# A change to a kernel

A Trainium2 kernel in Tile for eight cores. Each change is traced through the code before it is run; then its result is given, and at the end why.

## The inputs

From the reference program:

~~~python
kernel_name = 'mk_early_fusion_d1_tok_img768_r4_f88055'
~~~

The reference program's inputs, by name, type and shape, before any split over the cores:

~~~text
x: bfloat16 [8, 3, 64, 64]
txt: bfloat16 [8, 512, 192]
L0_tok_W: bfloat16 [192, 768]
L0_attn_ln1_w: bfloat16 [192]
L0_attn_ln1_b: bfloat16 [192]
L0_attn_ln2_w: bfloat16 [192]
L0_attn_ln2_b: bfloat16 [192]
L0_attn_decay: bfloat16 [192]
L0_attn_first: bfloat16 [192]
L0_attn_Wk_a: bfloat16 [192, 192]
L0_attn_Wv_a: bfloat16 [192, 192]
L0_attn_Wr_a: bfloat16 [192, 192]
L0_attn_Wo_a: bfloat16 [192, 192]
L0_attn_Wk_f: bfloat16 [768, 192]
L0_attn_Wv_f: bfloat16 [192, 768]
L0_attn_Wr_f: bfloat16 [192, 192]
L0_ffn_w1: bfloat16 [768, 192]
L0_ffn_b1: bfloat16 [768]
L0_ffn_alpha_w1: bfloat16 [768]
L0_ffn_alpha_a1: bfloat16 [192]
L0_ffn_w2: bfloat16 [192, 768]
L0_ffn_b2: bfloat16 [192]
L0_ffn_alpha_w2: bfloat16 [192]
L0_ffn_alpha_a2: bfloat16 [768]
~~~

## The kernel

This version passes the check below.

~~~python
import ml_dtypes
import numpy as np
import concourse.bass as bass
from concourse import mybir
ACT = mybir.ActivationFunctionType
ALU = mybir.AluOpType
AX = mybir.AxisListType
F32 = mybir.dt.float32
BF = mybir.dt.bfloat16
F16 = mybir.dt.float16
PSUM = bass.MemoryType.PSUM
T = 528
IMG = 16
EPS = 1e-5
MAG = 192.0
LN_SHIFT = 2.0 ** -20
def input_shard_spec():
    ax = ("core_a", "core_b", "hbm")
    return {"x": (ax, None, None, None), "txt": (ax, None, None)}
def _dct_kron():
    n = np.arange(16, dtype=np.float64)
    d = 2.0 * np.cos(np.pi * (2.0 * n[None, :] + 1.0) * n[:, None] / 32.0)
    return np.kron(d, d).T.astype(np.float32).copy()
def kernel(tc, ins, outs):
    nc = tc.nc
    out = outs[0]
    V, G, A, PE, SP = nc.vector, nc.gpsimd, nc.scalar, nc.tensor, nc.sync
    kron_c = nc.inline_tensor(_dct_kron().astype(ml_dtypes.bfloat16), name="kron_c")
    eye_c = nc.inline_tensor(np.eye(128).astype(ml_dtypes.bfloat16), name="eye_c")
    nosync = mybir.DependencyInfo(mybir.DependencyClass.NoSync, mybir.DependencyReason.DATA)
    def after(later, *earlier):
        for e in earlier:
            tc.add_manual_dep(later.ins, e.ins.name, nosync, reason="engine order")
    with (
        tc.tile_pool(name="const", bufs=1) as cp,
        tc.tile_pool(name="work", bufs=1) as wp,
        tc.tile_pool(name="rot", bufs=2) as rp,
        tc.tile_pool(name="mm", bufs=7, space=PSUM) as mp,
    ):
        def bank(dt=F32):
            return mp.tile([128, 512 if dt == F32 else 1024], dt, name="bk", tag="bk")
        ET = mybir.EngineType
        manual = tc.manual_schedule(engines={ET.PE, ET.DVE, ET.Activation, ET.Pool, ET.SP})
        manual.__enter__()
        A.preload_act_table_set("exp_and_others")
        prmA = wp.tile([128, 256], BF, name="prmA")
        prmB = wp.tile([128, 256], BF, name="prmB")
        prmC = wp.tile([128, 128], BF, name="prmC")
        xtok = wp.tile([4, 3, 4, 256], BF, name="xtok")
        h0 = wp.tile([128, 3, 192], BF, name="h0")
        h1 = wp.tile([128, 2, 192], BF, name="h1")
        htxt = [h0, h1]
        neghalf = cp.tile([128, 4], F32, name="neghalf")
        msk = cp.tile([128, 2], F32, name="msk")
        V.memset(neghalf[:], -0.5)
        V.memset(prmA[:], 0.0)
        V.memset(prmC[:], 0.0)
        V.memset(prmB[:], 0.0)
        V.memset(h0[:, 2, :], 0.0)
        V.memset(msk[0:64, :], 0.0)
        V.memset(msk[64:128, 0:1], 1.0)
        V.memset(msk[64:128, 1:2], -MAG)
        V.memset(msk[0:1, 1:2], 1.0)
        ident = cp.tile([128, 128], BF, name="ident")
        kron = cp.tile([128, 2, 256], BF, name="kron")
        junk = mp.tile([128, 512], F32, name="junk", bufs=1)
        def keep_warm(n):
            for _ in range(n):
                PE.matmul(junk[:], lhsT=ident[:], rhs=kron[:].rearrange("p b k -> p (b k)"), start=True, stop=True)
        txt = ins["txt"][0]
        for c in range(2):
            SP.dma_start(
                htxt[c][:, 0:2, :],
                txt[256 * c:256 * c + 256, :].rearrange("(p j) f -> p j f", j=2),
            )
        SP.dma_start(ident[:], eye_c[:])
        def nat(name, key):
            t = wp.tile([96, 2, 192], BF, name=name)
            SP.dma_start(t[:], ins[key][:, :].rearrange("(j p) c -> p j c", p=96))
            return t
        def row(eng, dst, key):
            eng.dma_start(dst, ins[key][:].rearrange("(o f) -> o f", o=1))
        for ch in range(3):
            SP.dma_start(
                xtok[:, ch].rearrange("w h (n m) -> w (h n) m", m=16),
                ins["x"][0, ch].rearrange("q (w m) -> w q m", m=16),
            )
        wk_n = nat("wk_n", "L0_attn_Wk_a")
        wv_n = nat("wv_n", "L0_attn_Wv_a")
        SP.dma_start(kron[:], kron_c[:].rearrange("(b p) k -> p b k", p=128))
        wtT = cp.tile([128, 6, 192], BF, name="wtT")
        SP.dma_start_transpose(wtT[:], ins["L0_tok_W"][:, :])
        wr_n = nat("wr_n", "L0_attn_Wr_a")
        w1n = wp.tile([128, 6, 192], BF, name="w1n")
        SP.dma_start(w1n[:], ins["L0_ffn_w1"][:, :].rearrange("(j p) c -> p j c", p=128))
        w2n = wp.tile([96, 2, 768], BF, name="w2n")
        SP.dma_start(w2n[:], ins["L0_ffn_w2"][:, :].rearrange("(j p) c -> p j c", p=96))
        wo_n = nat("wo_n", "L0_attn_Wo_a")
        wrf_n = nat("wrf_n", "L0_attn_Wr_f")
        wkfT = cp.tile([128, 2, 768], BF, name="wkfT")
        for b in range(2):
            SP.dma_start_transpose(wkfT[:, b:b + 1, :], ins["L0_attn_Wk_f"][:, 64 * b:64 * b + 128])
        wvfT = cp.tile([128, 6, 192], BF, name="wvfT")
        SP.dma_start_transpose(wvfT[:], ins["L0_attn_Wv_f"][:, :])
        row(G, prmA[0:1, 0:192], "L0_attn_ln1_w")
        row(G, prmA[1:2, 0:192], "L0_attn_ln1_b")
        row(G, prmA[2:3, 0:192], "L0_attn_decay")
        row(G, prmA[3:4, 0:192], "L0_attn_first")
        mv = wp.tile([128, 5, 2], F32, name="mv")
        veps = wp.tile([128, 10], F32, name="veps")
        sz = wp.tile([128, 5], F32, name="sz")
        rs1 = wp.tile([128, 5], F32, name="rs1")
        z = [wp.tile([128, 3, 192], BF, name="z0"), wp.tile([128, 2, 192], BF, name="z1")]
        x0 = [wp.tile([128, 3, 192], F32, name="x00"), wp.tile([128, 2, 192], F32, name="x01")]
        tiles = [(0, 0), (0, 1), (1, 0), (1, 1), (0, 2)]
        def ln_stats(lo, hi):
            sts = []
            for i in range(lo, hi):
                c, j = tiles[i]
                st = rp.tile([128, 6], F32, name="st1", bufs=5)
                V.bn_stats(st[:], htxt[c][:, j, :])
                sts.append(st)
            for i in range(lo, hi):
                V.bn_aggr(mv[:, i, :], sts[i - lo][:])
            V.tensor_scalar(veps[:, lo:hi], mv[:, lo:hi, 1], 1.0 + EPS, EPS * EPS, ALU.mult, ALU.add)
            G.tensor_tensor(sz[:, lo:hi], veps[:, lo:hi], neghalf[:, 0:hi - lo], ALU.pow)
        def ln_apply(lo, hi):
            for i in range(lo, hi):
                c, j = tiles[i]
                V.tensor_scalar(z[c][:, j, :], htxt[c][:, j, :], mv[:, i, 0:1], sz[:, i:i + 1], ALU.subtract, ALU.mult)
        def x0_pool(lo, hi):
            V.tensor_scalar(veps[:, 5 + lo:5 + hi], mv[:, lo:hi, 1], EPS, None, ALU.add)
            G.tensor_tensor(rs1[:, lo:hi], veps[:, 5 + lo:5 + hi], neghalf[:, 0:hi - lo], ALU.pow)
            for i in range(lo, hi):
                c, j = tiles[i]
                G.tensor_scalar(x0[c][:, j, :], htxt[c][:, j, :], mv[:, i, 0:1], rs1[:, i:i + 1], ALU.subtract, ALU.mult)
        ln_stats(0, 2)
        ln_stats(2, 4)
        for i, key in enumerate(("L0_ffn_alpha_a2", "L0_ffn_alpha_w1")):
            G.dma_start(prmC[6 * i:6 * i + 6, :], ins[key][:].rearrange("(j p) -> j p", p=128))
        row(G, prmB[0:1, 0:192], "L0_ffn_alpha_a1")
        row(G, prmB[1:2, 0:192], "L0_attn_ln2_w")
        row(G, prmB[2:3, 0:192], "L0_attn_ln2_b")
        row(G, prmB[3:4, 0:192], "L0_ffn_alpha_w2")
        px = bank(BF)
        for ch in range(3):
            for h in range(4):
                for b in range(2):
                    o = 32 * ch + 16 * b + 4 * h
                    PE.transpose(px[:, o:o + 4], xtok[:, ch, h, 128 * b:128 * b + 128], ident[0:4, 0:4])
        xT = wp.tile([128, 3, 2, 16], BF, name="xT")
        A.copy(xT[:].rearrange("p c b t -> p (c b t)"), px[:, 0:96])
        def wtrans(name, n, dup=False):
            ps = bank(BF)
            for b in range(2):
                for j in range(2):
                    PE.transpose(ps[:, 192 * b + 96 * j:192 * b + 96 * j + 96], n[:, j, 64 * b:64 * b + 128], ident[0:96, 0:96])
            src = ps[:, 0:384].rearrange("p (b f) -> p b f", b=2)
            t = cp.tile([128, 2, 256 if dup else 192], BF, name=name)
            A.copy(t[:, :, 0:192], src)
            if dup:
                A.copy(t[:, :, 192:256], src[:, :, 128:192])
            return t
        wkT = wtrans("wkT", wk_n, True)
        wvT = wtrans("wvT", wv_n)
        ln_apply(0, 2)
        def ptrans(prm, nr):
            V.tensor_copy(prm[0:nr, 192:256], prm[0:nr, 128:192])
            ps = bank(BF)
            for b in range(3):
                PE.transpose(ps[:, 4 * b:4 * b + 4], prm[:, 64 * b:64 * b + 128], ident[:, 0:4])
            return ps
        hT = wp.tile([128, 2, T], BF, name="hT")
        def z_T(c):
            pzs = []
            for b in range(2):
                pz = bank(BF)
                for j in range(2):
                    PE.transpose(pz[:, 128 * j:128 * j + 128], z[c][:, j, 64 * b:64 * b + 128], ident[:])
                pzs.append(pz)
            return pzs
        def hT_evac(c, pzs):
            for b in range(2):
                dst = hT[:, b, IMG + 256 * c:IMG + 256 * c + 256].rearrange("q (p j) -> q j p", j=2)
                src = pzs[b][:, 0:256].rearrange("q (j p) -> q j p", j=2)
                if b == 0:
                    V.tensor_scalar(dst, src, ln1w[b], ln1b[b], ALU.mult, ALU.add)
                else:
                    A.activation(dst, src, ACT.Identity, scale=ln1w[b], bias=ln1b[b])
        psA = ptrans(prmA, 4)
        pz0 = z_T(0)
        ln_apply(2, 4)
        pA_ = cp.tile([128, 3, 4], F32, name="pA_")
        V.tensor_copy(pA_[:].rearrange("p a b -> p (a b)"), psA[:, 0:12])
        V.memset(pA_[0:64, 1, 0:2], 0.0)
        ln1w = [pA_[:, b, 0:1] for b in range(2)]
        ln1b = [pA_[:, b, 1:2] for b in range(2)]
        hT_evac(0, pz0)
        pz1 = z_T(1)
        hT_evac(1, pz1)
        eud = cp.tile([128, 2, 2], F32, name="eud")
        A.activation(eud[:, 0, :], pA_[:, 0, 2:4], ACT.Exp, scale=1.0 / T)
        A.activation(eud[:, 1, :], pA_[:, 2, 2:4], ACT.Exp, scale=1.0 / T)
        edec = [eud[:, b, 0:1] for b in range(2)]
        eu = [eud[:, b, 1:2] for b in range(2)]
        yI = wp.tile([128, 256], BF, name="yI")
        V.memset(yI[:], 0.0)
        def proj(wT, c0, lo, hi, ps=None):
            ps = bank()[:, 0:hi - lo] if ps is None else ps
            for b in range(2):
                PE.matmul(ps, lhsT=wT[:, b, c0:c0 + 128], rhs=hT[:, b, lo:hi], start=(b == 0), stop=(b == 1))
            return ps
        eA = wp.tile([128, T], BF, name="eA")
        pA = wp.tile([128, T], BF, name="pA")
        mB = wp.tile([128, T], BF, name="mB")
        eB = wp.tile([128, T], BF, name="eB")
        tx = slice(IMG, T)
        im = slice(0, IMG)
        srcs = (eA, pA, mB)
        fwd = [wp.tile([128, T + 2], BF, name=f"fw{s}") for s in range(3)]
        bwd = [wp.tile([128, T + 2], BF, name=f"bw{s}") for s in range(3)]
        def scan_b(s, lo, hi, init):
            V.tensor_tensor_scan(
                bwd[s][:, lo:hi][:, ::-1], edec[s // 2].to_broadcast([128, hi - lo]),
                srcs[s][:, lo:hi][:, ::-1], init, ALU.mult, ALU.add)
        def scan_f(s, lo, hi, init):
            V.tensor_tensor_scan(
                fwd[s][:, lo + 1:hi + 1], edec[s // 2].to_broadcast([128, hi - lo]),
                srcs[s][:, lo:hi], init, ALU.mult, ALU.add)
        py = bank()
        for bo in range(2):
            for bi in range(2):
                PE.matmul(
                    py[:, 48 * bo:48 * bo + 48], lhsT=kron[:, bi, 128 * bo:128 * bo + 128],
                    rhs=xT[:, :, bi, :], start=(bi == 0), stop=(bi == 1))
        kA = proj(wkT, 0, IMG, T)
        A.copy(yI[:, 0:96], py[:, 0:96])
        A.activation(eA[:, tx], kA, ACT.Exp)
        vA = proj(wvT, 0, IMG, T)
        ph = bank()
        for j in range(6):
            o = 48 * (j % 2) + 16 * (j // 2)
            PE.matmul(ph[:, 0:192], lhsT=yI[:, o:o + 128], rhs=wtT[:, j, :], start=(j == 0), stop=(j == 5))
        kB = proj(wkT, 128, IMG, T)
        A.copy(h0[0:16, 2, :], ph[0:16, 0:192])
        A.activation(eB[64:128, tx], kB[64:128], ACT.Exp)
        A.activation(mB[0:64, tx], kB[0:64], ACT.Exp)
        vB = proj(wvT, 64, IMG, T)
        wrT = wtrans("wrT", wr_n)
        diag = [cp.tile([128, 128], BF, name=f"diag{b}") for b in range(2)]
        for b in range(2):
            V.tensor_scalar(diag[b][:], ident[:], eu[b], None, ALU.mult)
        scan_b(0, IMG, T, 0.0)
        V.tensor_tensor(pA[:, tx], vA, eA[:, tx], ALU.mult)
        ln_stats(4, 5)
        scan_b(1, IMG, T, 0.0)
        for s in range(3):
            G.memset(fwd[s][:, 0:1], 0.0)
            G.memset(bwd[s][:, T:T + 1], 0.0)
        sel = cp.tile([128, 2, 128], F32, name="sel")
        G.memset(sel[:], 1.0)
        G.memset(sel[:, 0, :], 0.0)
        G.memset(sel[0:1, 0, :], 1.0)
        yT = wp.tile([128, 2, T], BF, name="yT")
        G.memset(yT[0:64, 1, :], 0.0)
        m192 = cp.tile([128, 128], BF, name="m192")
        G.memset(m192[:], -MAG)
        th = wp.tile([128, 2, T], BF, name="th")
        rps = proj(wrT, 0, IMG, T)
        A.activation(th[:, 0, tx], rps, ACT.Tanh, scale=0.5)
        keep_warm(2)
        ln_apply(4, 5)
        V.tensor_tensor(mB[64:128, tx], vB[64:128], eB[64:128, tx], ALU.mult)
        x0_pool(0, 2)
        x0_pool(2, 4)
        x0_pool(4, 5)
        pz = bank(BF)
        for b in range(2):
            PE.transpose(pz[:, 16 * b:16 * b + 16], z[0][:, 2, 64 * b:64 * b + 128], ident[:, 0:16])
        for b in range(2):
            V.tensor_scalar(hT[:, b, im], pz[:, 16 * b:16 * b + 16], ln1w[b], ln1b[b], ALU.mult, ALU.add)
        scan_b(2, IMG, T, 0.0)
        keep_warm(2)
        pi = bank()
        for q, (wT, c0) in enumerate(((wkT, 0), (wkT, 128), (wvT, 0), (wvT, 64))):
            proj(wT, c0, 0, IMG, pi[:, 16 * q:16 * q + 16])
        pir = bank()
        for b in range(2):
            proj(wrT, 64 * b, 0, IMG, pir[:, 16 * b:16 * b + 16])
        A.activation(eA[:, im], pi[:, 0:16], ACT.Exp)
        A.activation(eB[64:128, im], pi[64:128, 16:32], ACT.Exp)
        A.activation(mB[0:64, im], pi[0:64, 16:32], ACT.Exp)
        rps = proj(wrT, 64, IMG, T)
        A.activation(th[:, 0, im], pir[:, 0:16], ACT.Tanh, scale=0.5)
        A.activation(th[:, 1, tx], rps, ACT.Tanh, scale=0.5)
        A.activation(th[:, 1, im], pir[:, 16:32], ACT.Tanh, scale=0.5)
        A.preload_act_table_set("natural_log_exp_and_others")
        psB = ptrans(prmB, 4)
        PE.transpose(psB[:, 16:20], prmB[:, 96:224], ident[:, 0:4])
        PE.transpose(psB[:, 32:44], prmC[:], ident[:, 0:12])
        keep_warm(6)
        V.tensor_tensor(pA[:, im], pi[:, 32:48], eA[:, im], ALU.mult)
        V.tensor_tensor(mB[64:128, im], pi[64:128, 48:64], eB[64:128, im], ALU.mult)
        w1d = nc.dram_tensor("w1d", [768, 192], BF)
        w2d = nc.dram_tensor("w2d", [192, 768], BF)
        w1T = cp.tile([128, 2, 768], BF, name="w1T")
        w2T = cp.tile([128, 6, 192], BF, name="w2T")
        b2bc = cp.tile([128, 192], BF, name="b2bc")
        SP.dma_start(b2bc[:], ins["L0_ffn_b2"][:].rearrange("(o f) -> o f", o=1).broadcast_to([128, 192]))
        def quant_w1():
            for j in range(6):
                V.tensor_scalar(w1n[:, j, :], w1n[:, j, :], raw1[:, j:j + 1], MAG, ALU.mult, ALU.add)
            V.tensor_scalar(w1n[:], w1n[:], MAG - 8.0, MAG + 7.0, ALU.max, ALU.min)
            V.tensor_scalar(w1n[:], w1n[:], MAG, None, ALU.subtract)
            SP.dma_start(w1d[:, :].rearrange("(j p) c -> p j c", p=128), w1n[:])
            for b in range(2):
                SP.dma_start_transpose(w1T[:, b:b + 1, :], w1d[:, 64 * b:64 * b + 128])
            row(SP, w1T[0:1, 1, :], "L0_ffn_b1")
        def quant_w2():
            for j in range(2):
                V.tensor_scalar(w2n[:, j, :], w2n[:, j, :], raw2[:, j:j + 1], MAG, ALU.mult, ALU.add)
            aw2a = cp.tile([96, 2], F32, name="aw2a")
            V.tensor_scalar(aw2a[:], aw2[:], amean[0:96, 1:2], None, ALU.mult)
            V.tensor_scalar(w2n[:], w2n[:], MAG - 8.0, MAG + 7.0, ALU.max, ALU.min)
            for j in range(2):
                V.tensor_scalar(w2n[:, j, :], w2n[:, j, :], MAG, aw2a[:, j:j + 1], ALU.subtract, ALU.mult)
            SP.dma_start(w2d[:, :].rearrange("(j p) c -> p j c", p=96), w2n[:])
            SP.dma_start_transpose(w2T[:], w2d[:, :])
        pB_ = cp.tile([128, 3, 4], F32, name="pB_")
        aw2 = cp.tile([96, 2], F32, name="aw2")
        pC_ = cp.tile([128, 12], F32, name="pC_")
        raw1 = cp.tile([128, 6], F32, name="raw1")
        raw2 = cp.tile([96, 2], F32, name="raw2")
        asum = cp.tile([128, 2], F32, name="asum")
        aw1 = pC_[:, 6:12]
        ln2w = [pB_[:, b, 1:2] for b in range(2)]
        ln2b = [pB_[:, b, 2:3] for b in range(2)]
        def params2():
            V.tensor_copy(pB_[:].rearrange("p a b -> p (a b)"), psB[:, 0:12])
            V.tensor_copy(pC_[:], psB[:, 32:44])
            V.tensor_copy(aw2[:, 0:1], psB[0:96, 3:4])
            V.tensor_copy(aw2[:, 1:2], psB[0:96, 19:20])
            V.memset(pB_[0:64, 1, 1:3], 0.0)
            V.reciprocal(raw1[:], aw1)
            V.tensor_reduce(asum[:, 0:1], prmB[:, 0:192], AX.X, ALU.add)
            V.tensor_reduce(asum[:, 1:2], pC_[:, 0:6], AX.X, ALU.add)
            V.reciprocal(raw2[:], aw2[:])
        amean = cp.tile([128, 2], F32, name="amean")
        def late_constants():
            V.tensor_scalar(amean[:, 0:1], pm[:, 0:1], 1.0 / 192, None, ALU.mult)
            V.tensor_scalar(amean[:, 1:2], pm[:, 1:2], 1.0 / 768, None, ALU.mult)
            ra = cp.tile([128, 2], F32, name="ramean")
            V.reciprocal(ra[:], amean[:])
            sc = cp.tile([128, 6], F32, name="sc1")
            V.tensor_scalar(sc[:], aw1, amean[:, 0:1], None, ALU.mult)
            lm = cp.tile([128, 2], F32, name="lim")
            lim16 = cp.tile([128, 2], BF, name="lim16")
            tmp2 = cp.tile([128, 2], F32, name="tmp2")
            V.tensor_scalar(tmp2[:, 0:1], ra[:, 1:2], -10.0, None, ALU.mult)
            V.tensor_scalar(tmp2[:, 1:2], ra[:, 1:2], 10.0, None, ALU.mult)
            V.tensor_tensor(lm[:, 0:1], tmp2[:, 0:1], tmp2[:, 1:2], ALU.min)
            V.tensor_tensor(lm[:, 1:2], tmp2[:, 0:1], tmp2[:, 1:2], ALU.max)
            V.tensor_scalar(lm[:, 0:1], lm[:, 0:1], -8.0, MAG, ALU.max, ALU.add)
            V.tensor_scalar(lm[:, 1:2], lm[:, 1:2], 7.0, MAG, ALU.min, ALU.add)
            V.tensor_copy(lim16[:], lm[:])
            V.tensor_copy(lm[:], lim16[:])
            return ra, sc, lm
        mine = [wp.tile([128, 2, 192], BF, name="mine0"), wp.tile([128, 2, 192], BF, name="mine1")]
        mineI = wp.tile([128, 192], BF, name="mineI")
        every = [wp.tile([128, 8, 2, 192], BF, name="every0"), wp.tile([128, 8, 2, 192], BF, name="every1")]
        everyI = wp.tile([16, 8, 192], BF, name="everyI")
        corr = cp.tile([128, 192], F32, name="corr")
        class Chunk:
            def __init__(self, c):
                self.c, self.nt, self.n = c, 3 - c, 272 - 16 * c
                self.lo = 272 * c
                self.hi = self.lo + self.n
            def tile(self, name, shape, dt):
                return wp.tile(shape, dt, name=f"{name}{self.c}")
            def cols(self, j):
                if j == 2:
                    return slice(0, 128)
                o = (IMG if self.c == 0 else 0) + 128 * j
                return slice(o, o + 128)
            def tcols(self, b, j):
                if j == 2:
                    return yT[:, b, 0:128]
                o = IMG + 256 * self.c
                return yT[:, b, o:o + 256].rearrange("q (p j) -> q j p", j=2)[:, j, :]
            def tokmajor(self, ps, fn):
                fn(slice(0, 2), ps[0][:, 0:384].rearrange("p (j f) -> p j f", j=2))
                if self.nt == 3:
                    fn(slice(2, 3), ps[1][:, 0:192].rearrange("p (j f) -> p j f", j=1))
            def tokbanks(self):
                return [bank() for _ in range(self.nt - 1)]
            def slot(self, ps, j):
                return ps[j // 2][:, 192 * (j % 2):192 * (j % 2) + 192]
        def merge_pe(k):
            n, lo, hi = k.n, k.lo, k.hi
            k.mp = []
            for s in range(3):
                p = bank()
                PE.matmul(p[:, 0:n], lhsT=ident[:], rhs=bwd[s][:, lo + 1:hi + 1], start=True, stop=False)
                PE.matmul(p[:, 0:n], lhsT=diag[s // 2][:], rhs=srcs[s][:, lo:hi], start=False, stop=False)
                PE.matmul(p[:, 0:n], lhsT=ident[:], rhs=fwd[s][:, lo:hi], start=False, stop=True)
                k.mp.append(p)
            k.ld = k.tile("ld", [128, 2, 272], F32)
            A.activation(k.ld[:, 0, 0:n], k.mp[0][:, 0:n], ACT.Ln, scale=LN_SHIFT)
            A.activation(k.ld[64:128, 1, 0:n], k.mp[2][0:64, 0:n], ACT.Ln, scale=LN_SHIFT)
            A.activation(k.ld[:, 0, 0:n], k.ld[:, 0, 0:n], ACT.Exp, scale=-1.0)
            A.activation(k.ld[64:128, 1, 0:n], k.ld[64:128, 1, 0:n], ACT.Exp, scale=-1.0)
        def merge_dve(k):
            n, lo, hi, ld = k.n, k.lo, k.hi, k.ld
            V.scalar_tensor_tensor(ld[:, 0, 0:n], th[:, 0, lo:hi], 1.0, ld[:, 0, 0:n], ALU.add, ALU.mult)
            V.scalar_tensor_tensor(ld[64:128, 1, 0:n], th[64:128, 1, lo:hi], 1.0, ld[64:128, 1, 0:n], ALU.add, ALU.mult)
            V.scalar_tensor_tensor(yT[:, 0, lo:hi], ld[:, 0, 0:n], 0.5 * LN_SHIFT, k.mp[1][:, 0:n], ALU.mult, ALU.mult)
            V.scalar_tensor_tensor(yT[64:128, 1, lo:hi], ld[64:128, 1, 0:n], 0.5 * LN_SHIFT, k.mp[2][64:128, 0:n], ALU.mult, ALU.mult)
        def stats(k, src, name):
            mvl = k.tile(name + "mv", [128, 3, 2], F32)
            sts = [rp.tile([128, 6], F32, name="st", bufs=6) for _ in range(k.nt)]
            for j in range(k.nt):
                V.bn_stats(sts[j][:], src[:, j, :])
            for j in range(k.nt):
                V.bn_aggr(mvl[:, j, :], sts[j][:])
            ve = k.tile(name + "ve", [128, 3], F32)
            V.tensor_scalar(ve[:, 0:k.nt], mvl[:, 0:k.nt, 1], EPS, None, ALU.add)
            rs = k.tile(name + "rs", [128, 3], F32)
            G.tensor_tensor(rs[:, 0:k.nt], ve[:, 0:k.nt], neghalf[:, 0:k.nt], ALU.pow)
            return mvl, rs
        def attn_pe(k):
            k.po = k.tokbanks()
            for j in range(k.nt):
                for b in range(2):
                    PE.matmul(k.slot(k.po, j), lhsT=k.tcols(b, j), rhs=woT[:, b, :], start=(b == 0), stop=(b == 1))
        def attn_dve(k):
            k.x1 = k.tile("x1", [128, 3, 192], F32)
            k.tokmajor(k.po, lambda s, p: V.tensor_tensor(k.x1[:, s, :], p, x0[k.c][:, s, :], ALU.add))
            k.mv2, k.rs2 = stats(k, k.x1, "l2")
        def hx_pool(k):
            k.hx = k.tile("hx", [128, 3, 192], F32)
            G.tensor_tensor(k.hx[:, 0:k.nt, :], k.x1[:, 0:k.nt, :], htxt[k.c][:], ALU.add)
        def to_T(k, src, fn):
            for b in range(2):
                pz = bank(BF)
                for j in range(k.nt):
                    m = IMG if j == 2 else 128
                    o = k.cols(j).start
                    PE.transpose(pz[:, o:o + m], src[:, j, 64 * b:64 * b + 128], ident[:, 0:m])
                fn(b, pz[:, 0:k.n])
        def ln2_z(k):
            k.z2 = k.tile("z2", [128, 3, 192], BF)
            for j in range(k.nt):
                V.tensor_scalar(k.z2[:, j, :], k.x1[:, j, :], k.mv2[:, j, 0:1], k.rs2[:, j:j + 1], ALU.subtract, ALU.mult)
        def ln2_T(k):
            k.h2 = k.tile("h2", [128, 2, 272], BF)
            def ev(b, s):
                if b == 0:
                    V.tensor_scalar(k.h2[:, b, 0:k.n], s, ln2w[b], ln2b[b], ALU.mult, ALU.add)
                else:
                    A.activation(k.h2[:, b, 0:k.n], s, ACT.Identity, scale=ln2w[b], bias=ln2b[b])
            to_T(k, k.z2, ev)
        def chan(k, wT, src, ms, evac):
            for m in ms:
                ps = bank()
                for b in range(2):
                    PE.matmul(ps[:, 0:k.n], lhsT=wT[:, b, 128 * m:128 * m + 128], rhs=src[:, b, 0:k.n], start=(b == 0), stop=(b == 1))
                evac(m, ps[:, 0:k.n])
        def kf_part(k, ms):
            if ms[0] == 0:
                k.kr = k.tile("kr", [128, 6, 272], BF)
                k.kf = k.tile("kf", [128, 6, 272], BF)
            def ev(m, ps):
                A.activation(k.kr[:, m, 0:k.n], ps, ACT.Relu, scale=0.5 ** 0.5)
                if m % 2:
                    d = k.kr[:, m - 1:m + 1, 0:k.n]
                    E = G if m == 1 else V
                    E.tensor_tensor(k.kf[:, m - 1:m + 1, 0:k.n], d, d, ALU.mult)
            chan(k, wkfT, k.h2, ms, ev)
        def gate(k):
            pr = k.tokbanks()
            for j in range(k.nt):
                for b in range(2):
                    PE.matmul(k.slot(pr, j), lhsT=k.h2[:, b, k.cols(j)], rhs=wrfT[:, b, :], start=(b == 0), stop=(b == 1))
            k.sg = k.tile("sg", [128, 3, 192], F32)
            k.tokmajor(pr, lambda s, p: A.activation(k.sg[:, s, :], p, ACT.Tanh, scale=0.5))
        def pv_pe(k):
            k.pv = k.tokbanks()
            for j in range(k.nt):
                for q in range(6):
                    PE.matmul(k.slot(k.pv, j), lhsT=k.kf[:, q, k.cols(j)], rhs=wvfT[:, q, :], start=(q == 0), stop=(q == 5))
        def hp_dve(k):
            nt = k.nt
            k.hp = k.tile("hp", [128, 3, 192], F32)
            for j in range(nt):
                V.scalar_tensor_tensor(k.hp[:, j, :], k.sg[:, j, :], 1.0, k.slot(k.pv, j), ALU.add, ALU.mult)
                if j:
                    V.tensor_tensor(k.hp[:, j - 1, :], k.hp[:, j - 1, :], k.hx[:, j - 1, :], ALU.add)
            V.tensor_tensor(k.hp[:, nt - 1, :], k.hp[:, nt - 1, :], k.hx[:, nt - 1, :], ALU.add)
            k.mv3, k.rs3 = stats(k, k.hp, "l3")
        def hxc_pool(k):
            nt = k.nt
            G.tensor_tensor(k.hx[:, 0:nt, :], k.hp[:, 0:nt, :], corr[:].unsqueeze(1).to_broadcast([128, nt, 192]), ALU.add)
        def xq_scale(k):
            nt = k.nt
            s3 = k.tile("s3", [128, 3], F32)
            V.tensor_scalar(s3[:, 0:nt], k.rs3[:, 0:nt], ramean[:, 0:1], None, ALU.mult)
            o3 = k.tile("o3", [128, 3], F32)
            V.tensor_tensor(o3[:, 0:nt], k.mv3[:, 0:nt, 0], s3[:, 0:nt], ALU.mult)
            V.tensor_scalar(o3[:, 0:nt], o3[:, 0:nt], -1.0, MAG, ALU.mult, ALU.add)
            k.xq = k.tile("xq", [128, 3, 192], BF)
            for j in range(nt):
                V.tensor_scalar(k.xq[:, j, :], k.hp[:, j, :], s3[:, j:j + 1], o3[:, j:j + 1], ALU.mult, ALU.add)
        def xq_T(k):
            nt = k.nt
            V.tensor_scalar(k.xq[:, 0:nt, :], k.xq[:, 0:nt, :], MAG - 8.0, MAG + 7.0, ALU.max, ALU.min)
            k.xqT = k.tile("xqT", [128, 2, 272], BF)
            def ev(b, s):
                if b == 0:
                    V.tensor_scalar(k.xqT[:, b, 0:k.n], s, MAG, None, ALU.subtract)
                else:
                    A.activation(k.xqT[:, b, 0:k.n], s, ACT.Identity, scale=msk[:, 0:1], bias=msk[:, 1:2])
            to_T(k, k.xq, ev)
        def ffn1(k, ms):
            if ms[0] == 0:
                k.ge = k.tile("ge", [128, 6, 272], F16)
                k.hq = k.tile("hq", [128, 6, 272], BF)
            def ev(m, ps):
                A.activation(k.ge[:, m, 0:k.n], ps, ACT.Gelu, scale=sc1[:, m:m + 1])
                if m % 2:
                    d = k.hq[:, m - 1:m + 1, 0:k.n]
                    V.tensor_scalar(d, k.ge[:, m - 1:m + 1, 0:k.n], ramean[:, 1:2], MAG, ALU.mult, ALU.add)
                    V.tensor_scalar(d, d, lim[:, 0:1], lim[:, 1:2], ALU.max, ALU.min)
            chan(k, w1T, k.xqT, ms, ev)
        def ffn2_pe(k):
            k.p2 = k.tokbanks()
            for j in range(k.nt):
                for q in range(6):
                    PE.matmul(k.slot(k.p2, j), lhsT=k.hq[:, q, k.cols(j)], rhs=w2T[:, q, :], start=(q == 0), stop=(q == 5))
        def fin(k):
            def f(s, p):
                d = mineI[:].unsqueeze(1) if s.start == 2 else mine[k.c][:]
                V.tensor_tensor(d, p, k.hx[:, s, :], ALU.add)
            k.tokmajor(k.p2, f)
        k0, k1 = Chunk(0), Chunk(1)
        R6 = list(range(6))
        for s in range(3):
            scan_f(s, 0, 272, 0.0)
        for s in range(3):
            scan_b(s, 0, IMG, bwd[s][:, IMG:IMG + 1])
        merge_pe(k0)
        for s in range(3):
            scan_f(s, 272, T, fwd[s][:, 272:273])
        params2()
        merge_pe(k1)
        pm = bank()
        for b in range(2):
            PE.matmul(pm[:, b:b + 1], lhsT=sel[:, b, :], rhs=asum[:, b:b + 1], start=True, stop=True)
        woT = wtrans("woT", wo_n)
        merge_dve(k0)
        attn_pe(k0)
        wrfT = wtrans("wrfT", wrf_n)
        A.preload_act_table_set("gelu_and_others")
        keep_warm(4)
        quant_w1()
        attn_dve(k0)
        merge_dve(k1)
        attn_pe(k1)
        keep_warm(6)
        attn_dve(k1)
        ln2_z(k0)
        ln2_T(k0)
        hx_pool(k0)
        kf_part(k0, R6[0:2])
        ln2_z(k1)
        hx_pool(k1)
        kf_part(k0, R6[2:4])
        ramean, sc1, lim = late_constants()
        kf_part(k0, R6[4:6])
        gate(k0)
        ln2_T(k1)
        pv_pe(k0)
        kf_part(k1, R6[0:4])
        quant_w2()
        hp_dve(k0)
        kf_part(k1, R6[4:6])
        gate(k1)
        keep_warm(2)
        pv_pe(k1)
        xq_scale(k0)
        xq_T(k0)
        keep_warm(2)
        hp_dve(k1)
        pc = bank()
        ffn1(k0, R6[0:2])
        xq_scale(k1)
        ffn1(k0, R6[2:4])
        xq_T(k1)
        for j in range(6):
            PE.matmul(pc[:, 0:192], lhsT=m192[:], rhs=w2T[:, j, :], start=(j == 0), stop=(j == 5))
        ffn1(k0, R6[4:6])
        V.tensor_tensor(corr[:], pc[:, 0:192], b2bc[:], ALU.add)
        hxc_pool(k0)
        hxc_pool(k1)
        ffn1(k1, R6[0:2])
        ffn2_pe(k0)
        ffn1(k1, R6[2:4])
        fin(k0)
        ffn1(k1, R6[4:6])
        ffn2_pe(k1)
        fin(k1)
        with tc.collective(
            replica_groups=[list(range(8))], shared_outs=[every[0][:], everyI[:], every[1][:]], sems=2,
        ) as cc:
            sem0, sem1 = cc.sems
            def send(dst, src, sem):
                return cc.remote_dma_broadcast_einops(dst, src, remote_sem=sem, repeat="R p f -> S p R f")
            def send_c(c, sem):
                return send(every[c][:].rearrange("p r j f -> p r (j f)"), mine[c][:].rearrange("p j f -> p (j f)"), sem)
            inc = send_c(0, sem0)
            inc += send(everyI[:], mineI[0:16, :], sem0)
            inc1 = send_c(1, sem1)
            cc.wait_inc(sem0, inc, acquire=[every[0][:], everyI[:]])
            cc.wait_inc(sem1, inc1, acquire=[every[1][:]])
            for c in range(2):
                SP.dma_start(
                    out[:, 16 + 256 * c:16 + 256 * c + 256, :].rearrange("r (p j) f -> p r (j f)", j=2),
                    every[c][:].rearrange("p r j f -> p r (j f)"),
                )
                if c == 0:
                    SP.dma_start(out[:, 0:16, :].rearrange("r p f -> p r f"), everyI[:])
        manual.__exit__(None, None, None)
~~~

## The check

Each version is built for the chip and then run in the instruction-level simulator with its race detector on. The run must end, and the outputs must be finite and agree with the reference within bounds. A version can fail by a data race, a semaphore race, a deadlock, NaN or inf, wrong values, a read of memory that it has not written, or a refusal by the build. The simulator fills memory that was never written with NaN and refuses most reads of bytes that still belong to an earlier tile. Tile gives a tile its slot at its first write; tiles of one tag take their slots in the order in which the code first writes them, while other ready work may be reordered; a deadlock over slots is found when the kernel is built. The race detector takes semaphore waits and drains, with what follows from them, as order. Queue order serves between TensorE's matmuls and transposes, except in the row-tile case below; on another engine it does not order a compute instruction's write after an earlier compute instruction's read, whatever the distance. It also counts as data races, when nothing orders them, two engines on one PSUM bank and 32-partition quadrant, reads included; two matmuls from different row tiles of one tiling mode into one bank and quadrant; and two Pool instructions in which different Q7 cores both read or both write the same 16 partitions, the cores being counted from each operand's start partition. A wait on an engine's compute instruction covers its earlier compute instructions. Most reads of SBUF or PSUM bytes last written under another tensor's name are refused, padding included.

## Change 1, to the kernel above

~~~diff
--- before.py
+++ after.py
@@ -258,9 +258,9 @@
             G.memset(fwd[s][:, 0:1], 0.0)
             G.memset(bwd[s][:, T:T + 1], 0.0)
         sel = cp.tile([128, 2, 128], F32, name="sel")
-        G.memset(sel[:], 1.0)
+        G.memset(sel[:, 1, :], 1.0 / 768)
         G.memset(sel[:, 0, :], 0.0)
-        G.memset(sel[0:1, 0, :], 1.0)
+        G.memset(sel[0:1, 0, :], 1.0 / 192)
         yT = wp.tile([128, 2, T], BF, name="yT")
         G.memset(yT[0:64, 1, :], 0.0)
         m192 = cp.tile([128, 128], BF, name="m192")
@@ -347,23 +347,22 @@
             V.reciprocal(raw2[:], aw2[:])
         amean = cp.tile([128, 2], F32, name="amean")
         def late_constants():
-            V.tensor_scalar(amean[:, 0:1], pm[:, 0:1], 1.0 / 192, None, ALU.mult)
-            V.tensor_scalar(amean[:, 1:2], pm[:, 1:2], 1.0 / 768, None, ALU.mult)
+            V.tensor_copy(amean[:], pm[:, 0:2])
             ra = cp.tile([128, 2], F32, name="ramean")
             V.reciprocal(ra[:], amean[:])
             sc = cp.tile([128, 6], F32, name="sc1")
-            V.tensor_scalar(sc[:], aw1, amean[:, 0:1], None, ALU.mult)
+            G.tensor_scalar(sc[:], aw1, amean[:, 0:1], None, ALU.mult)
             lm = cp.tile([128, 2], F32, name="lim")
             lim16 = cp.tile([128, 2], BF, name="lim16")
             tmp2 = cp.tile([128, 2], F32, name="tmp2")
-            V.tensor_scalar(tmp2[:, 0:1], ra[:, 1:2], -10.0, None, ALU.mult)
-            V.tensor_scalar(tmp2[:, 1:2], ra[:, 1:2], 10.0, None, ALU.mult)
-            V.tensor_tensor(lm[:, 0:1], tmp2[:, 0:1], tmp2[:, 1:2], ALU.min)
-            V.tensor_tensor(lm[:, 1:2], tmp2[:, 0:1], tmp2[:, 1:2], ALU.max)
-            V.tensor_scalar(lm[:, 0:1], lm[:, 0:1], -8.0, MAG, ALU.max, ALU.add)
-            V.tensor_scalar(lm[:, 1:2], lm[:, 1:2], 7.0, MAG, ALU.min, ALU.add)
-            V.tensor_copy(lim16[:], lm[:])
-            V.tensor_copy(lm[:], lim16[:])
+            G.tensor_scalar(tmp2[:, 0:1], ra[:, 1:2], -10.0, None, ALU.mult)
+            G.tensor_scalar(tmp2[:, 1:2], ra[:, 1:2], 10.0, None, ALU.mult)
+            G.tensor_tensor(lm[:, 0:1], tmp2[:, 0:1], tmp2[:, 1:2], ALU.min)
+            G.tensor_tensor(lm[:, 1:2], tmp2[:, 0:1], tmp2[:, 1:2], ALU.max)
+            G.tensor_scalar(lm[:, 0:1], lm[:, 0:1], -8.0, MAG, ALU.max, ALU.add)
+            G.tensor_scalar(lm[:, 1:2], lm[:, 1:2], 7.0, MAG, ALU.min, ALU.add)
+            G.tensor_copy(lim16[:], lm[:])
+            G.tensor_copy(lm[:], lim16[:])
             return ra, sc, lm
         mine = [wp.tile([128, 2, 192], BF, name="mine0"), wp.tile([128, 2, 192], BF, name="mine1")]
         mineI = wp.tile([128, 192], BF, name="mineI")
@@ -470,7 +469,10 @@
                 k.kr = k.tile("kr", [128, 6, 272], BF)
                 k.kf = k.tile("kf", [128, 6, 272], BF)
             def ev(m, ps):
-                A.activation(k.kr[:, m, 0:k.n], ps, ACT.Relu, scale=0.5 ** 0.5)
+                if m == 5:
+                    V.tensor_scalar(k.kr[:, m, 0:k.n], ps, 0.0, 0.5 ** 0.5, ALU.max, ALU.mult)
+                else:
+                    A.activation(k.kr[:, m, 0:k.n], ps, ACT.Relu, scale=0.5 ** 0.5)
                 if m % 2:
                     d = k.kr[:, m - 1:m + 1, 0:k.n]
                     E = G if m == 1 else V
@@ -560,44 +562,41 @@
         attn_pe(k0)
         wrfT = wtrans("wrfT", wrf_n)
         A.preload_act_table_set("gelu_and_others")
-        keep_warm(4)
-        quant_w1()
-        attn_dve(k0)
+        keep_warm(3)
         merge_dve(k1)
         attn_pe(k1)
         keep_warm(6)
+        attn_dve(k0)
+        ramean, sc1, lim = late_constants()
         attn_dve(k1)
         ln2_z(k0)
+        ln2_z(k1)
         ln2_T(k0)
         hx_pool(k0)
-        kf_part(k0, R6[0:2])
-        ln2_z(k1)
+        ln2_T(k1)
         hx_pool(k1)
-        kf_part(k0, R6[2:4])
-        ramean, sc1, lim = late_constants()
-        kf_part(k0, R6[4:6])
+        quant_w1()
+        kf_part(k0, R6)
         gate(k0)
-        ln2_T(k1)
+        quant_w2()
+        kf_part(k1, R6[0:4])
         pv_pe(k0)
-        kf_part(k1, R6[0:4])
-        quant_w2()
-        hp_dve(k0)
         kf_part(k1, R6[4:6])
         gate(k1)
-        keep_warm(2)
+        hp_dve(k0)
         pv_pe(k1)
+        hp_dve(k1)
+        keep_warm(3)
         xq_scale(k0)
         xq_T(k0)
-        keep_warm(2)
-        hp_dve(k1)
         pc = bank()
         ffn1(k0, R6[0:2])
         xq_scale(k1)
         ffn1(k0, R6[2:4])
         xq_T(k1)
+        ffn1(k0, R6[4:6])
         for j in range(6):
             PE.matmul(pc[:, 0:192], lhsT=m192[:], rhs=w2T[:, j, :], start=(j == 0), stop=(j == 5))
-        ffn1(k0, R6[4:6])
         V.tensor_tensor(corr[:], pc[:, 0:192], b2bc[:], ALU.add)
         hxc_pool(k0)
         hxc_pool(k1)
~~~

### Trace

1. The diff, hunk by hunk.
 - `sel`: plane 1 is now filled with 1/768, plane 0 with 0, and row 0 of plane 0 with 1/192.
 - `late_constants`: one `V.tensor_copy(amean[:], pm[:, 0:2])` replaces two scaled copies. `sc`, `tmp2`, `lm` and `lim16` move from V to G. `amean` and `ra` stay on V.
 - `kf_part`: for m == 5 the Relu moves from A to a V `tensor_scalar` reading the PSUM bank.
 - Main sequence: `merge_dve(k1)`/`attn_pe(k1)` precede `attn_dve(k0)`. `late_constants` comes right after that. Both `ln2_z`/`ln2_T` run early. `quant_w1` and `quant_w2` move. `hp_dve(k0)` and `hp_dve(k1)` move. The `pc` matmuls follow the last `ffn1(k0, ...)`. `keep_warm` counts change. This touches tag `bk` (7 slots), `junk`, tag `st`, `w1d`, `w2d`, `w1T`, `w2T`.

2. `sel` coverage. Shape is [128, 2, 128]. `sel[:, 1, :]` covers plane 1 and `sel[:, 0, :]` covers plane 0, so no element stays unwritten. The overwrite `sel[0:1, 0, :]` starts at partition 0, which core 0 owns in both memsets, so no two Q7 cores write the same 16 partitions. Nothing is open here.

3. The scale factors. Old: pm column 0 = sum over p of sel[p,0,m]*asum[p,0] = asum[0,0], then times 1/192. New: asum[0,0]/192 directly. Old column 1 = the sum of all 128 entries of asum[:,1], then times 1/768. New: each term is multiplied by 1/768 first. Both factors are fp32 in an F32 matmul that already carried the fp32 `asum`, so only last-bit differences arise. Is the old factor left in as well? The two `1.0 / 192` and `1.0 / 768` lines are deleted, so nothing is scaled twice. Column 0's row 0 of `asum` is the row-0 sum of `prmB`, `L0_ffn_alpha_a1`, 192 values. Column 1 sums `pC_[:, 0:6]`, 768 values. The divisors match.

4. Are both columns of `pm` valid when copied? The matmuls write `pm[:, b:b + 1]` for b = 0, 1, each with start and stop True. By the Trainium skill's PSUM page, the second start clears written bits over the bank but not data, so column 0 keeps its value. The V copy reads two fp32 columns, which is legal, and `amean` is [128,2] F32. Closed.

5. Pool operands. `G.tensor_scalar(sc[:], aw1, amean[:, 0:1], ...)` reads `aw1 = pC_[:, 6:12]`, an SBUF tile written in `params2`, and `amean` in SBUF. `ra`, `tmp2`, `lm`, `lim16` are all `cp` tiles in SBUF. Does any moved G line touch PSUM, which GpSimd cannot? The only PSUM read is the `pm` copy, kept on V. Every operand starts at partition 0 with 128 partitions, so core k handles the same 16 partitions in all of them and no cross-core read arises. Elementwise min, max, add, mult with immediates resemble the kernel's existing `G.tensor_scalar` (pointer scalars) and `G.tensor_tensor`. The Trainium skill does not give a per-ALU-op list for Pool, so a refusal of min/max is a small residual risk.

6. The last two copies: `G.tensor_copy(lim16[:], lm[:])` then `G.tensor_copy(lm[:], lim16[:])`. The second overwrites what the first reads. The second also reads what the first writes, so Tile's dependency wait on the first's completion covers its read as well. The in-place `lm[:, 0:1]` lines follow their writers through the same tracked dependencies. V readers of `lim`, `ramean` and A's `sc1` come much later, in `ffn1`, with tracked cross-engine waits. No race follows.

7. Values of `lm`: min(-10r, 10r), then max with -8, plus 192; the upper side likewise with 7. The operations and their order are unchanged, and the rounding to bf16 still passes through `lim16`.

8. `kf_part`, m == 5. Old: relu(x*0.7071). New: max(x, 0)*0.7071. With a positive factor these are equal. One PSUM tensor input, bf16 SBUF output: legal on V. The following `tensor_tensor` at m = 5 uses E = V and reads `kr[:, 4:6]`; slot 4 was written by A at m = 4, slot 5 by V. Both are tracked. Only V reads the m = 5 bank, after PE's stop matmul. No bank conflict.

9. Slots of `bk`. The build can deadlock if a first write needs an eighth tile while the seven held tiles are released only later in program order. Walk:
 - `merge_pe(k0)`: psB plus 3 = 4. `params2` releases psB; k0.mp[0] is released after its Ln on A. `merge_pe(k1)`: k0.mp1, mp2 plus 3 = 5; its mp[0] then goes.
 - `pm`: 4+1 = 5; woT 6, released by A's copies. `merge_dve(k0)` frees two, leaving k1.mp1, mp2, pm = 3.
 - `attn_pe(k0)` adds 2 = 5; wrfT makes 6, then 5. New `merge_dve(k1)` frees 2 = 3; `attn_pe(k1)` adds 1 = 4.
 - `attn_dve(k0)` leaves 2, `late_constants` leaves 1, `attn_dve(k1)` leaves 0.
 - `ln2_T` on both chunks: one bank per b. `kf_part(k0, R6)`: one bank per m. `gate(k0)`: 2, released by Tanh.
 - `pv_pe(k0)` holds 2; `kf_part(k1, R6[4:6])` adds 1; `gate(k1)` adds 1. `hp_dve(k0)` frees 2, `pv_pe(k1)` takes 1, `hp_dve(k1)` frees it.
 - `ffn1` one per m; `pc` 1, released by `corr`; `ffn2_pe(k0)` 2; `ffn2_pe(k1)` at most 1 after `fin(k0)`.
 The peak from `pm` on is 6, under 7. `junk` has its own slot. No wait points forward.

10. Definitions before use in the new order. `attn_pe(k1)` reads yT columns 272..527, which `merge_dve(k1)` writes, but text chunk 1 is tokens at IMG+256 = 272 up to 528: covered. `ln2_z(k1)` needs `k1.mv2`, set by `attn_dve(k1)` just before. `ln2_T(k1)` needs `k1.z2`: `ln2_z(k1)` precedes. `kf_part(k1, R6[0:4])` needs `k1.h2`: present, and its first part has ms[0] == 0, so `kr`, `kf` are created. `pv_pe(k0)` follows all six `kf` slices; `pv_pe(k1)` follows `kf_part(k1, R6[4:6])`. `hp_dve(k0)` needs `sg`, `pv`, `hx`: from `gate(k0)`, `pv_pe(k0)`, `hx_pool(k0)`. `hp_dve(k1)` likewise. `xq_scale` needs `ramean`, now earlier. Closed.

11. Weights. `quant_w1` now follows both `hx_pool` calls; its stores and transposes to `w1T` precede `ffn1(k0, ...)`. `quant_w2` reads `amean[0:96, 1:2]` and `aw2`, both earlier, and writes `w2T` before the `pc` matmuls. Both transposes are still issued on SP only, so the one-stream warning for crossbar transposes is kept. `pc` is first written after `ffn1(k0, R6[4:6])` and `corr` is read by `hxc_pool` after it.

12. ACT tables. `gelu_and_others` is still preloaded after `merge_pe(k1)`'s Ln and Exp, which remain earlier in A's order. The moved `merge_dve(k1)` has only V work, so no Ln or Exp falls after the switch.

13. Rotating stats: `st` has 6 slots. `stats(k0)` uses 3 and `stats(k1)` 2, each consumed by its own `bn_aggr`. The G `pow` of k0 comes before the Pool constants and nothing forward is awaited.

14. Weighing. The riskiest new accesses are the Pool `lm`/`lim16` chain, closed by the read-after-write between its two copies and by 128-partition alignment, and the reordered `bk` use, closed by the peak of 6 against 7. The residual doubts are Pool's acceptance of min/max and tiny rounding shifts of `amean`. The forecast is that it passes.

Verdict before the run: it passes the check (chance of passing: 88 in 100).

### Result

The version was refused by the build.

~~~text
AssertionError: tensor_tensor on nc.gpsimd: min with in0 dt.float32, in1 dt.float32 and out dt.float32 has no Pool-engine datapath: with a floating-point out the Pool engine runs only pow, or add, subtract and mult on floating-point inputs (neuron-cc: NCC_IBIR766 "the Pool engine only supports pow/add/subtract/mult for float TensorTensor", or NCC_IXCG966 / NCC_IXCG083 when in0 is a 32- or 64-bit integer); use nc.vector.tensor_tensor
~~~

## Trying a fix

The message refuses a `tensor_tensor` on `nc.gpsimd` with op min, where both inputs and the output are float32: the Pool engine's float form takes only pow, add, subtract and mult. The line is `G.tensor_tensor(lm[:, 0:1], tmp2[:, 0:1], tmp2[:, 1:2], ALU.min)`, since `tmp2` and `lm` are both F32; the change moved it from V to G. The build stops there, so the next line, the same form with `ALU.max`, is never reached, but it has the same fault. Step 5 allowed for a refusal and then weighed it as small. The other `G.tensor_tensor` calls use pow, add or mult. A repair can run these two on an engine that accepts them. V did so before the change; the scaling, clamping and rounding lines are of other forms and can stay on Pool.

~~~diff
--- before.py
+++ after.py
@@ -358,6 +358,6 @@
             G.tensor_scalar(tmp2[:, 0:1], ra[:, 1:2], -10.0, None, ALU.mult)
             G.tensor_scalar(tmp2[:, 1:2], ra[:, 1:2], 10.0, None, ALU.mult)
-            G.tensor_tensor(lm[:, 0:1], tmp2[:, 0:1], tmp2[:, 1:2], ALU.min)
-            G.tensor_tensor(lm[:, 1:2], tmp2[:, 0:1], tmp2[:, 1:2], ALU.max)
+            V.tensor_tensor(lm[:, 0:1], tmp2[:, 0:1], tmp2[:, 1:2], ALU.min)
+            V.tensor_tensor(lm[:, 1:2], tmp2[:, 0:1], tmp2[:, 1:2], ALU.max)
             G.tensor_scalar(lm[:, 0:1], lm[:, 0:1], -8.0, MAG, ALU.max, ALU.add)
             G.tensor_scalar(lm[:, 1:2], lm[:, 1:2], 7.0, MAG, ALU.min, ALU.add)
~~~

Both refused forms return to V, with unchanged values. The chain gains two crossings, `tmp2` from G to V and `lm` from V to G, each tracked by Tile and each pointing backward in program order, so no cycle arises. No tile or bank is added. The main risk is that the Pool `tensor_scalar` lines with max and min meet a refusal of their own, which the first one would have hidden; the reordered banks look sound at seven slots. Chance of passing: 80 in 100.

The patched version passed the check.

The run confirms that the `min` and `max` lines build on V and that the Pool `tensor_scalar` lines with max and min, which the forecast doubted, are accepted. It was not run on a chip. The patch cures the fault for the check and gives up Pool placement for two lines. No other printed Pool `tensor_tensor` needs mending. The run passed the change's hunks together, so none is proven alone.

## Why change 1 failed

The rule comes from the message: with a floating-point out, a Pool `tensor_tensor` runs only pow, or add, subtract and mult on floating-point inputs. Before the change both two-tensor lines ran on V, where the same build accepted min and max. That placement alone protected them; shapes, dtypes and values did not change with the move. `ALU.max` and `ALU.min` against an immediate in a Pool `tensor_scalar` are accepted in the patched version.

On a chip. The build refuses this version, so no program exists and nothing reaches a chip.

The trace in hindsight. Step 5 went wrong. It looked at the moved G lines and let them through because "Elementwise min, max, add, mult with immediates resemble the kernel's existing" Pool calls, leaving "a small residual risk". The two-tensor `min` and `max` lines take no immediate, so they had to be compared with `tensor_tensor` calls, not with `tensor_scalar`.

The original kernel's Pool `tensor_tensor` calls show only `ALU.pow`, `ALU.mult` (in `kf_part`) and `ALU.add` (in `hx_pool` and `hxc_pool`). None uses min or max, so the resemblance did not cover the new operations. Sorting the moved lines by instruction and operation would have singled out these two.

Step 6 also misplaces one reader: on V, `ramean` is first read in `xq_scale(k0)`, before any `ffn1`, so the readers it lists are not all in `ffn1`. Tile tracks that read like the others, so the refusal does not turn on it.

To carry over. When elementwise lines move from the vector engine to Pool, check each instruction and operation pair on its own: by the message, a float-output `tensor_tensor` there has only pow, add, subtract and mult, and a `tensor_scalar` with min or max is no evidence for a two-tensor min or max.
